# A change to a kernel

A Trainium2 kernel in raw Bass. Each change is traced through the code before it is run; then its result is given, and at the end why.

## The inputs

The reference program's inputs, by name, type and shape:

~~~text
x: float32 [2, 512, 128]
ctx_1024: float32 [2, 32, 128]
L0_attn_rms1_w: float32 [128]
L0_attn_rms2_w: float32 [128]
L0_attn_in_proj_w: float32 [128, 512]
L0_attn_conv_w: float32 [256, 1, 4]
L0_attn_conv_b: float32 [256]
L0_attn_x_proj_w: float32 [256, 96]
L0_attn_dt_proj_w: float32 [64, 256]
L0_attn_dt_proj_b: float32 [256]
L0_attn_A_log: float32 [256, 16]
L0_attn_D_skip: float32 [256]
L0_attn_out_proj_w: float32 [256, 128]
L0_attn_router_w: float32 [128, 8]
L0_attn_Wg: float32 [8, 128, 512]
L0_attn_Wu: float32 [8, 128, 512]
L0_attn_Wd: float32 [8, 512, 128]
L0_xattn_Wq: float32 [128, 128]
L0_xattn_Wkv: float32 [128, 256]
L0_xattn_Wo: float32 [128, 128]
L0_xattn_rel_bias: float32 [32, 16]
L0_ffn_Wqkv: float32 [6, 128, 3072]
L0_ffn_q_scale: float32 [6, 64]
L0_ffn_k_scale: float32 [6, 64]
L0_ffn_Wo: float32 [6, 1024, 128]
L0_ffn_ln_g: float32 [6, 128]
L0_ffn_ln_b: float32 [6, 128]
L0_ffn_W1: float32 [6, 128, 682]
L0_ffn_b1: float32 [6, 682]
L0_ffn_W2: float32 [6, 341, 128]
L0_ffn_b2: float32 [6, 128]
~~~

## The kernel

This version passes the check below. Parts that the changes do not touch are left out, as marked.

~~~python
import numpy as np
import concourse.bass as bass
from concourse import mybir
from contextlib import ExitStack
F32 = mybir.dt.float32
F32R = mybir.dt.float32r
BF16 = mybir.dt.bfloat16
ACT = mybir.ActivationFunctionType
ALU = mybir.AluOpType
AX = mybir.AxisListType.X
P = 128
BATCH = 2
SEQ = 512
DIM = 128
LAYERS = 6
HEADS = 16
DH = 64
WIN = 32
DT_RANK = 64
STATES = 16
EXPERTS = 8
KEYS = 32
BUCKETS = 32
SPAN = SEQ + KEYS
HID = int(DIM * 4 * 2 / 3)
QK_SCALE = 8.0
SS_SCALE = 65536.0
class Flow:
    def __init__(self, sem, per):
        self.sem = sem
        self.per = per
    def at(self, turn, n):
        return self.sem, turn * self.per + n
    def any(self, turn, n):
        return not isinstance(turn, int) or turn * self.per + n > 0
def at_layer(ap, turn):
    one = ap[bass.ds(turn, 1)]
    return one.rearrange("o p n -> (o p) n" if len(ap.shape) == 3 else "o p m n -> (o p) m n")
# ... lines 39 to 46 left out
def build_mamba(nc, ctx, x, h1, weights, d, C):
    def sb(name, shape, dt=F32):
        return ctx.enter_context(nc.sbuf_tensor("ma_" + name, shape, dt))
    def flow(name, per=0):
        return Flow(C["sems"].enter_context(nc.semaphore("ma_" + name)), per)
    ps = C["psum"]
# ... lines 53 to 79 left out
    DECAY, SPARE, SUM, B_BANK, C_BANK = (0, 1, 2), 3, 4, 6, 7
# ... lines 81 to 111 left out
    def _(pe):
        mm = nc.tensor.matmul
# ... lines 114 to 116 left out
        def convolved(b, k, bank):
            for i in range(4):
                last = mm(ps[:, bank, :], conv_w[:, i, k, :], hn[:, b, i:i + SEQ], start=(i == 0), stop=(i == 3))
# ... lines 120 to 122 left out
        def low_rank(b, bank):
            pe.wait_ge(silu_done.sem, 4 * b + 2)
            for k in range(2):
                last = mm(ps[:, bank, :], proj_w[:, k, :], xc[:, b, k, :], start=(k == 0), stop=(k == 1))
# ... lines 127 to 149 left out
        def out_proj(b):
            pe.wait_ge(gate_step.sem, 3 * b + 3)
            for k in range(2):
                last = mm(ps[:, SPARE, :], out_w[:, k, :], gated[:, b, k, :], start=(k == 0), stop=(k == 1))
# ... lines 154 to 206 left out
        A = nc.scalar.activation
# ... lines 208 to 280 left out
    def _(dv):
# ... lines 282 to 318 left out
        def gate(b):
# ... lines 320 to 388 left out
GATE, UP, DOWN = range(3)
class ExpertWeights:
    def __init__(self, nc, ctx, C):
        def sb(name, shape):
            return ctx.enter_context(nc.sbuf_tensor("mo_" + name, shape, F32))
        self.all = sb("w", [P, 2, 3, 4 * P])
# ... lines 395 to 399 left out
def build_moe(nc, ctx, x, h1, x1, weights, cross, d, C):
    def sb(name, shape, dt=F32):
        return ctx.enter_context(nc.sbuf_tensor("mo_" + name, shape, dt))
    def flow(name, per=0):
        return Flow(C["sems"].enter_context(nc.semaphore("mo_" + name)), per)
    ps = C["psum"]
# ... lines 406 to 411 left out
    G = [sb(f"gate{i}", [P, 8, EXPERTS]) for i in range(7)]
# ... lines 413 to 428 left out
    w_high_done, w_low_done = flow("w_high_done", 6), flow("w_low_done", 6)
    gate_done, up_done, silu_done = flow("gate_done", 16), flow("up_done", 16), flow("silu_done", 16)
# ... lines 431 to 466 left out
    def _(pe):
# ... lines 468 to 471 left out
        for tile in range(8):
            b, t0 = tile // 4, tile % 4 * 128
            pe.wait_ge(*hn_done.at(1, b + 1))
# ... lines 475 to 482 stand in the diff
            nc.tensor.matmul(out, w_hi, low, start=False, stop=False)
            return nc.tensor.matmul(out, w_lo, high, start=False, stop=stop)
        def down(turn, i):
            e, b = i // 2 % 2, i % 2
            pe.wait_ge(*hid_low_done.at(turn, 4 * i + 4))
            if wy_done.any(turn, i - 1):
                pe.wait_ge(*wy_done.at(turn, i - 1))
            for j in range(4):
                last = product(ps[:, 4 + b, :], DOWN, e, j, hid_high[:, 4 * b + j, :], hid_low[:, 4 * b + j, :], j == 0, j == 3)
            last.then_inc(down_done.sem, 1)
        def body(turn):
            for i in range(4):
# ... lines 495 to 499 left out
                for j in range(4):
# ... lines 501 to 510 left out
                    if is_turn(turn, 0) and n == 2:
                        pe.wait_ge(weight_done.sem, 1)
                        pe.wait_ge(cross.line_copied.sem, 2)
                        for tile in range(8):
                            last = nc.tensor.transpose(ps[0:EXPERTS, 6 + tile // 4, tile % 4 * P:tile % 4 * P + P], G[6][:, tile, :], C["ident"])
# ... lines 516 to 524 left out
    def _(ac):
        A = nc.scalar.activation
# ... lines 527 to 529 left out
        for b in range(2):
            ac.wait_ge(*ms_done.at(1, b + 1))
            A(rn[:, b, :], ps[:, b, :], ACT.Ln, bias=C["eps"]).then_inc(ln_done.sem, 1)
            ac.wait_ge(*ln_done.at(1, b + 1))
            A(rn[:, b, :], rn[:, b, :], ACT.Exp, scale=-0.5).then_inc(r_done.sem, 1)
        def weight_high(turn, e, k):
            ac.wait_ge(*weights.loaded[e % 2].at(turn, 48 * (1 + e // 2)))
            if down_done.any(turn, 2 * e - 2):
                ac.wait_ge(*down_done.at(turn, 2 * e - 2))
            A(w_high[:, e % 2, k, :], weights.all[:, e % 2, k, :], ACT.Copy).then_inc(w_high_done.sem, 1)
        for k in range(3):
            weight_high(0, 0, k)
        for b in range(2):
            ac.wait_ge(*hn_done.at(1, b + 1))
            A(hn_high[:, b, :], hn[:, b, :], ACT.Copy).then_inc(hn_high_done.sem, 1)
# ... lines 545 to 552 stand in the diff
            if down_done.any(turn, n // 4 - 1):
                ac.wait_ge(*down_done.at(turn, n // 4 - 1))
            A(hid_high[:, n % 8, :], hidden[:, n % 4, :], ACT.Copy).then_inc(hid_high_done.sem, 1)
        def body(turn):
            for n in range(16):
                ac.wait_ge(*gate_done.at(turn, n + 1))
                if hid_done.any(turn, n - 1):
# ... lines 560 to 586 left out
        at = [0]
# ... lines 588 to 656 left out
    def _(pool):
# ... lines 658 to 674 left out
        for b in range(2):
            nc.gpsimd.tensor_tensor(total[:, b, :], x[:, b, :], h1[:, b, :], ALU.add).then_inc(acc_done.sem, 1)
        all_turns(pool, body)
        accumulate(TURNS - 1, 3)
class CrossPlaces:
    LOADS = (("wq", "xwq", [P, P]), ("wk", "xwk", [P, P]), ("wv", "xwv", [P, P]), ("wo", "xwo", [P, P]), ("ctxT", "ctxT", [P, 2, 4, KEYS]),
             ("head_of", "head_of", [P, HEADS]), ("quarter", "quarter", [P, HEADS]))
    def __init__(self, nc, ctx, C):
        def sb(name, shape):
            return ctx.enter_context(nc.sbuf_tensor("cr_" + name, shape, F32))
        def flow(name):
# ... lines 686 to 702 stand in the diff
            sp.dma_start(self.place["bias"][:, tile], src).then_inc(self.bias_in.sem, 16)
def build_cross(nc, ctx, x1, x2, Y, places, stack, d, C):
    def sb(name, shape, dt=F32):
        return ctx.enter_context(nc.sbuf_tensor("cr_" + name, shape, dt))
    def flow(name, per=0):
        return Flow(C["sems"].enter_context(nc.semaphore("cr_" + name)), per)
    ps = C["psum"]
    wq, wk, wv, wo, ctxT, head_of, quarter, bias = (places.place[n] for n in ("wq", "wk", "wv", "wo", "ctxT", "head_of", "quarter", "bias"))
    qT = sb("qT", [P, 2, SEQ])
# ... lines 712 to 719 left out
    oT = sb("oT", [P, 2, SEQ])
# ... lines 721 to 725 left out
    q_done, q_copied, k_done, kbd_done, v_done, vbd_done = (flow(n) for n in ("q_done", "q_copied", "k_done", "kbd_done", "v_done", "vbd_done"))
# ... lines 727 to 735 left out
    def _(pe):
# ... lines 737 to 750 left out
        def turn(u):
# ... lines 752 to 755 left out
            for g in range(4):
                last = nc.tensor.transpose(ps[:, 2 + u % 2, 128 * g:128 * g + 128], pr[:, u % 3, 4 * g:4 * g + 4, :].rearrange("p h k -> p (h k)"), C["ident"])
            last.then_inc(t_done.sem, 1)
        def values(u):
# ... lines 760 to 762 left out
            for g in range(4):
                last = nc.tensor.matmul(ps[32 * g:32 * g + 32, 4 + b, t0:t0 + 128], vbd[:, b, 4 * g:4 * g + 4, :].rearrange("p h d -> p (h d)"),
# ... lines 765 to 787 left out
        A = nc.scalar.activation
# ... lines 789 to 810 left out
    def _(dv):
# ... lines 812 to 857 left out
        v.tensor_copy(Y[0:64, :, 0:SEQ], x2[0:64]).then_inc(placed.sem, 1)
        v.tensor_copy(Y[64:128, :, 1:], x2[64:128]).then_inc(placed.sem, 1)
    @block.gpsimd
    def _(pool):
        stack.clear(nc.gpsimd)
        for u in range(8):
            i = u % 2
            pool.wait_ge(rec_done.sem, u + 1)
            nc.gpsimd.tensor_tensor(pr[:, u % 3], pr[:, u % 3], ri[:, i, :].unsqueeze(2).to_broadcast([P, HEADS, KEYS]), ALU.mult).then_inc(norm_done.sem, 1)
class StackPlaces:
    def __init__(self, nc, ctx, C):
        def sb(name, shape):
# ... lines 870 to 891 stand in the diff
    def load_scale(self, sp, d, layer):
        sp.dma_start(self.rope_scale[:], at_layer(d["rope_scale"], layer)).then_inc(self.scale_in.sem, 16)
    def load_first(self, sp, d):
        sp.dma_start(self.table[:], d["rope"]).then_inc(self.table_in.sem, 16)
# ... lines 896 to 902 stand in the diff
            engine.memset(part, 0.0).then_inc(self.pads_zero.sem, 1)
def build_stack(nc, ctx, Y, places, spare, d, C):
    def sb(name, shape, dt=F32):
        return ctx.enter_context(nc.sbuf_tensor("st_" + name, shape, dt))
    def flow(name, per):
        return Flow(C["sems"].enter_context(nc.semaphore("st_" + name)), per)
    ps = C["psum"]
    QK_BANKS = ps[:, 0:2, :]
    V_BANK, NORM_BANK, SCORE_BANK, TURN_BANK = (ps[:, 2 + i, :] for i in range(4))
    OUT_BANK = [ps[:, 6, :], ps[:, 7, :]]
    UNITS, PARTS = 16, 8
    w_high, w_low = sb("w_high", [P, PARTS, 2 * P], F32R), sb("w_low", [P, PARTS, 2 * P], F32R)
    y_high, y_low = sb("y_high", [P, 2, SEQ], F32R), sb("y_low", [P, 2, SEQ], F32R)
    scaled = sb("scaled", [P, 2, 2, 2, SEQ])
# ... lines 917 to 928 stand in the diff
    rs = sb("rs", [P, 2, 8])
    ri = sb("ri", [P, 2, 8])
# ... lines 931 to 948 stand in the diff
        "qk_done", "sq_done", "sq_summed", "norm_done", "ln_done", "r_done", "rope_done"))
    product_done, add_done = flow("product_done", 2 * UNITS), flow("add_done", 2 * UNITS)
    v_done, v_copied = flow("v_done", UNITS), flow("v_copied", UNITS)
    score_done, mx_done, sub_done, exp_done, sum_done, rec_done, pn_done, t_done, o_copied, pv_done = (flow(n, UNITS) for n in (
        "score_done", "mx_done", "sub_done", "exp_done", "sum_done", "rec_done", "pn_done", "t_done", "o_copied", "pv_done"))
    pt_copied = flow("pt_copied", 2 * UNITS)
    wo_step = flow("wo_step", UNITS)
    res1_done, res2_done = flow("res1_done", 4), flow("res2_done", 4)
    stat_done, centre_step, rstd_step = flow("stat_done", 4), flow("centre_step", 6), flow("rstd_step", 6)
    up_done, gate_done, act_done, w2_step = flow("up_done", 12), flow("gate_done", 6), flow("act_done", 6), flow("w2_step", 6)
    ROWS = [P, P, HID - 2 * P]
    class Steps:
# ... lines 961 to 963 left out
        def unit(self, n):
            return (n >= 0 or not self.first) and (n < UNITS or not self.last)
        def resplit(self, job, stage):
            return stage == 3 and (job < 0 or not self.last)
        def stage(self, t):
            job, stage = t // 8 - 1, t % 8
# ... lines 970 to 973 left out
        for turn in range(1, LAYERS - 1):
# ... lines 975 to 978 left out
    def _(sp):
        def load_ffn(layer):
            sp.dma_start(w1[:], at_layer(d["w1"], layer)).then_inc(ffn_in.sem, 16)
            for j, rows in enumerate(ROWS):
                sp.dma_start(w2[0:rows, j, :], at_layer(d["w2"], layer)[j * P:j * P + rows, :]).then_inc(ffn_in.sem, 16)
            sp.dma_start(ffn_param[:], at_layer(d["ffn_param"], layer)).then_inc(ffn_in.sem, 16)
        def place_heads(s, h):
# ... lines 986 to 988 left out
            if score_done.any(s.turn, 2 * g - 2):
                sp.wait_ge(*score_done.at(s.turn, 2 * g - 2))
            for pair in range(2):
                for part in range(2):
                    if which == 0:
                        src, dst = 64 * pair, 64 * part
                        sp.dma_start(qT[dst:dst + 64, r, pair, :], turned[src:src + 64, h % 4, part, :]).then_inc(heads_in[r][pair].sem, 16)
                    else:
                        for head in range(2):
# ... lines 998 to 1005 stand in the diff
            turn = s.turn
# ... lines 1007 to 1013 stand in the diff
                    places.load_wo(sp, d, turn, 1)
                if t == 5:
                    if res2_done.any(turn, 0):
                        sp.wait_ge(*res2_done.at(turn, 0))
# ... lines 1018 to 1037 stand in the diff
        mm = nc.tensor.matmul
# ... lines 1039 to 1045 stand in the diff
                pe.wait_ge(*product_done.at(s.turn, 2 * h))
            for part in range(2):
                cols = slice(P * part, P * part + P)
                mm(ps[:, part, :], w_high[:, i, cols], y_high[:, b, :], start=True, stop=False)
                mm(ps[:, part, :], w_low[:, i, cols], y_high[:, b, :], start=False, stop=False)
                if i == 0 and part == 0:
                    pe.wait_ge(*y_low_done.at(s.turn, h // 8 + 1))
                last = mm(ps[:, part, :], w_high[:, i, cols], y_low[:, b, :], start=False, stop=True)
            last.then_inc(qk_done.sem, 1)
        def head_norm(s, h):
            pe.wait_ge(*sq_summed.at(s.turn, h + 1))
            if ln_done.any(s.turn, h):
# ... lines 1058 to 1072 stand in the diff
            r = g % 2
            pe.wait_ge(*heads_in[r][pair].at(s.turn, HEADS_IN * (g // 2) + HEADS_IN))
            if sub_done.any(s.turn, n):
                pe.wait_ge(*sub_done.at(s.turn, n))
            mm(SCORE_BANK, C["ident16"], C["mask16"], start=True, stop=False, skip_group_check=True)
            for odd in range(2):
                for i in range(2):
                    for tile in range(4):
                        t0 = P * tile + 64 * i + WIN * odd
                        rows = slice(WIN * tile, WIN * tile + WIN)
                        last = mm(SCORE_BANK[rows].rearrange("p (o h i k) -> p o h i k", o=2, h=2, i=2)[:, odd, :, i, :],
                                  qT[:, r, pair, t0:t0 + WIN], k_blocks[:, r, pair, :, t0:t0 + 64],
                                  start=False, stop=(odd == 1 and i == 1), skip_group_check=True)
            last.then_inc(score_done.sem, 1)
        def turn_probs(s, n):
            r = n % 2
            pe.wait_ge(*pn_done.at(s.turn, n + 1))
            if o_copied.any(s.turn, n):
                pe.wait_ge(*o_copied.at(s.turn, n))
            for j in range(4):
# ... lines 1093 to 1108 stand in the diff
            b, pair = n // 8 % 2, n % 8
            if n >= 0:
                pe.wait_ge(*wo_in[pair // 4].at(s.turn, 16))
            pe.wait_ge(*o_copied.at(s.turn, n + 1))
            mm(OUT_BANK[b], wo[:, pair, :], oT[:, n % 2, :], start=(pair == 0), stop=(pair == 7)).then_inc(wo_step.sem, 1)
        def mean(s, job):
            pe.wait_ge(*res1_done.at(s.turn, 2 * job + 2))
            mm(OUT_BANK[job % 2], C["mean_ones"], Y[:, job % 2, 0:SEQ], start=True, stop=True).then_inc(stat_done.sem, 1)
        def variance(s, job):
            pe.wait_ge(*rstd_step.at(s.turn, 3 * job + 1))
            mm(OUT_BANK[job % 2], C["mean_ones"], dsq[:], start=True, stop=True).then_inc(stat_done.sem, 1)
        def up_gate(s, t, job, j):
            if j == 0:
# ... lines 1122 to 1128 stand in the diff
            mm(bank[0:ROWS[j], :], w1[:, HID + P * j:HID + P * j + ROWS[j]], xn[:], start=True, stop=True).then_inc(up_done.sem, 1)
        def up_value(s, t, job, j):
# ... lines 1131 to 1137 stand in the diff
        def down(s, job):
            pe.wait_ge(*act_done.at(s.turn, 3 * job + 3))
            for j in range(3):
                mm(OUT_BANK[job % 2], w2[0:ROWS[j], j, :], act[0:ROWS[j], j, :], start=(j == 0), stop=(j == 2)).then_inc(w2_step.sem, 1)
        def body(s):
            for t in s.range:
                job, stage = s.stage(t)
                if stage == 1:
# ... lines 1146 to 1148 left out
                if s.unit(t + 4):
                    project(s, t + 4)
                if stage == 2:
                    up_value(s, t, job, 0)
                    up_value(s, t, job, 1)
                if stage == 3:
                    up_value(s, t, job, 2)
                if s.unit(t) and t >= 0:
# ... lines 1157 to 1164 stand in the diff
                    mean(s, job)
                if stage in (1, 2):
                    up_gate(s, t, job, 0 if stage == 1 else 2)
                if stage == 3:
                    down(s, job)
                if s.unit(t) and t >= 0:
                    values(s, t)
                if stage == 1:
# ... lines 1173 to 1176 left out
    def _(ac):
        A = nc.scalar.activation
# ... lines 1179 to 1191 left out
        def scale_table(s, which, ahead):
            ac.wait_ge(*scale_in.at(s.turn, 16 * ahead + 16))
            for part in range(2):
                col = 2 * which + part
                A(scaled[:, which, :, part, :], table[:, 2 * which:2 * which + 2, :], ACT.Copy, scale=rope_scale[:, col:col + 1]).then_inc(scaled_done.sem, 1)
        def copy_out(s, n):
            ac.wait_ge(*pv_done.at(s.turn, n + 1))
            if wo_step.any(s.turn, n - 1):
                ac.wait_ge(*wo_step.at(s.turn, n - 1))
            A(oT[:, n % 2, :], TURN_BANK, ACT.Copy).then_inc(o_copied.sem, 1)
        def copy_probs(s, n):
            r = n % 2
            ac.wait_ge(*t_done.at(s.turn, n + 1))
            for half in range(2):
# ... lines 1206 to 1223 stand in the diff
                if stage == 1:
                    ac.wait_ge(*stat_done.at(s.turn, 2 * job + 2))
                    if centre_step.any(s.turn, 3 * job):
                        ac.wait_ge(*centre_step.at(s.turn, 3 * job))
                    A(rstd[:], OUT_BANK[job % 2], ACT.Ln, bias=C["eps"]).then_inc(rstd_step.sem, 1)
                    ac.wait_ge(*rstd_step.at(s.turn, 3 * job + 2))
                    A(rstd[:], rstd[:], ACT.Exp, scale=-0.5).then_inc(rstd_step.sem, 1)
                if s.unit(t + 4):
                    square(s, t + 4)
                if t >= -1 and s.unit(t + 1):
                    n = t + 1
                    ac.wait_ge(*sub_done.at(s.turn, n + 1))
# ... lines 1236 to 1243 stand in the diff
                if t >= 0 and s.unit(t):
                    copy_out(s, t)
                if stage == 0:
                    ac.wait_ge(*centre_step.at(s.turn, 3 * job + 1))
                    if stat_done.any(s.turn, 2 * job):
                        ac.wait_ge(*stat_done.at(s.turn, 2 * job))
                    A(dsq[:], dx[:], ACT.Square).then_inc(rstd_step.sem, 1)
                if stage == 1:
# ... lines 1252 to 1261 left out
                if s.resplit(job, stage):
                    ac.wait_ge(*res2_done.at(s.turn, 2 * job + 2))
                    A(y_high[:, job % 2, :], Y[:, job % 2, 0:SEQ], ACT.Copy).then_inc(y_high_done.sem, 1)
        nc.scalar.preload_act_table_set("natural_log_exp_and_others")
        for b in range(2):
            A(y_high[:, b, :], Y[:, b, 0:SEQ], ACT.Copy).then_inc(y_high_done.sem, 1)
        ac.wait_ge(table_in.sem, 16)
# ... lines 1269 to 1272 left out
    @block.vector
    def _(dv):
        v = nc.vector
# ... lines 1276 to 1281 stand in the diff
            dv.wait_ge(*scaled_done.at(s.turn, 4 * (h // 16) + 2 * which + 2))
            if add_done.any(s.turn, 2 * h):
                dv.wait_ge(*add_done.at(s.turn, 2 * h))
            v.tensor_tensor(sin_part[:], QK_BANKS, scaled[:, which, 1], ALU.mult).then_inc(product_done.sem, 1)
            v.tensor_tensor(cos_part[:, which], QK_BANKS, scaled[:, which, 0], ALU.mult).then_inc(product_done.sem, 1)
        def normalise_heads(s, h):
# ... lines 1288 to 1290 left out
            for pair in range(2):
                if heads_in[g % 2][pair].any(s.turn, HEADS_IN * (g // 2)):
                    dv.wait_ge(*heads_in[g % 2][pair].at(s.turn, HEADS_IN * (g // 2)))
# ... lines 1294 to 1308 left out
        def centre(s, job):
# ... lines 1310 to 1314 left out
            v.tensor_tensor(dx[:], Y[:, job % 2, 0:SEQ], OUT_BANK[job % 2], ALU.subtract).then_inc(centre_step.sem, 1)
        def scale_centred(s, job):
            dv.wait_ge(*ffn_in.at(s.turn, 80 * (job + 1) if job < 1 else 80))
            dv.wait_ge(*rstd_step.at(s.turn, 3 * job + 3))
            if up_done.any(s.turn, 6 * job):
                dv.wait_ge(*up_done.at(s.turn, 6 * job))
            v.tensor_tensor(xn[:], dx[:], rstd[:], ALU.mult).then_inc(centre_step.sem, 1)
            dv.wait_ge(*centre_step.at(s.turn, 3 * job + 2))
            v.tensor_scalar(xn[:], xn[:], ffn_param[:, 0:1], ffn_param[:, 1:2], ALU.mult, ALU.add).then_inc(centre_step.sem, 1)
        def gated(s, job, j):
            rows = ROWS[j]
            dv.wait_ge(*gate_done.at(s.turn, 3 * job + j + 1))
# ... lines 1327 to 1333 stand in the diff
                job, stage = s.stage(t)
                n = t + 1
                if t >= -1 and s.unit(n):
# ... lines 1337 to 1339 left out
                    if sub_done.any(s.turn, n - 1):
# ... lines 1341 to 1378 left out
                if s.resplit(job, stage):
                    dv.wait_ge(*y_high_done.at(s.turn, job + 3))
                    v.tensor_tensor(y_low[:, job % 2, :], Y[:, job % 2, 0:SEQ], y_high[:, job % 2, :], ALU.subtract).then_inc(y_low_done.sem, 1)
        for b in range(2):
            dv.wait_ge(y_high_done.sem, b + 1)
            v.tensor_tensor(y_low[:, b, :], Y[:, b, 0:SEQ], y_high[:, b, :], ALU.subtract).then_inc(y_low_done.sem, 1)
        dv.wait_ge(pads_zero.sem, 3)
        high_weights(Steps(0, True, False), 0, 0)
        all_turns(dv, body)
# ... lines 1388 to 1395 stand in the diff
                    low_weights(s, t + 5, 0)
                h = t + 4
                if s.unit(h):
                    pool.wait_ge(*sq_done.at(s.turn, h + 1))
                    if norm_done.any(s.turn, h):
                        pool.wait_ge(*norm_done.at(s.turn, h))
                    nc.gpsimd.tensor_tensor(sq_sum[:], sq[:, 0, :], sq[:, 1, :], ALU.add).then_inc(sq_summed.sem, 1)
                if s.unit(h):
                    which = h % 2
                    pool.wait_ge(*product_done.at(s.turn, 2 * h + 2))
                    nc.gpsimd.tensor_tensor(cos_part[:, which, 0, :], cos_part[:, which, 0, :], sin_part[:, 1, :], ALU.subtract).then_inc(add_done.sem, 1)
                    nc.gpsimd.tensor_tensor(cos_part[:, which, 1, :], cos_part[:, which, 1, :], sin_part[:, 0, :], ALU.add).then_inc(add_done.sem, 1)
# ... lines 1408 to 1418 left out
def build_last_norm(nc, ctx, x2, Y, out, C):
    def sb(name, shape, dt=F32):
        return ctx.enter_context(nc.sbuf_tensor("la_" + name, shape, dt))
    ps = C["psum"]
# ... lines 1423 to 1426 left out
    sum_done = Flow(C["sems"].enter_context(nc.semaphore("la_sum_done")), 4)
    stored = Flow(C["sems"].enter_context(nc.semaphore("la_stored")), 32)
    s = C["norm"](2)
    def rows(b):
# ... lines 1431 to 1453 left out
    def _(dv):
        for b in range(2):
            for f in range(2):
                half = slice(64 * f, 64 * f + 64)
# ... lines 1458 to 1463 left out
def program(nc, d, out, probes=None):
    d = {**d, "line": nc.dram_tensor("bias_line", (HEADS, SPAN), F32).ap(),
         "gates": nc.dram_tensor("gate_rows", (EXPERTS, BATCH, SEQ), F32).ap()}
    with ExitStack() as ctx:
        def sb(name, shape, dt=F32):
            return ctx.enter_context(nc.sbuf_tensor(name, shape, dt))
        C = {"sems": ctx, "psum": ctx.enter_context(nc.psum_tensor("banks", [P, 8, 512], F32))}
        Y = sb("stream", [P, 2, SEQ + 1])
# ... lines 1472 to 1498 left out
        h1 = ctx.enter_context(nc.sbuf_tensor("h1", [P, 2, SEQ], F32))
        x1 = ctx.enter_context(nc.sbuf_tensor("x1", [P, 2, SEQ], F32))
        weights = ExpertWeights(nc, ctx, C)
        with ExitStack() as part:
            build_mamba(nc, part, x, h1, weights, d, C)
        probe("h1", h1, 1)
        cross = CrossPlaces(nc, ctx, C)
        with ExitStack() as part:
            build_moe(nc, part, x, h1, x1, weights, cross, d, C)
        probe("x1", x1, 2)
        stack = StackPlaces(nc, ctx, C)
        with ExitStack() as part:
# ... lines 1511 to 1517 stand in the diff
def stack_constants():
    half = np.arange(0, DH, 2, dtype=np.float32)
    inv_freq = (1.0 / np.float32(10000.0) ** (half / np.float32(DH))).astype(np.float32)
    t = np.arange(SEQ, dtype=np.float32)
    fr = t[:, None] * inv_freq[None, :]
    bs = (half + np.float32(0.4 * DH)) / np.float32(1.4 * DH)
    power = (t - SEQ // 2) / np.float32(WIN // 2)
# ... lines 1525 to 1535 left out
    return dict(rope=rope, c_mask16=mask, c_ident=np.eye(128, dtype=np.float32), c_ident16=np.eye(128).astype(np.dtype("bfloat16")),
                c_head_ones=ho, c_mean_ones=np.full((128, 128), 1 / 128, np.float32))
def stack_inputs(Wqkv, q_scale, k_scale, Wo, ln_g, ln_b, W1, b1, W2, b2):
    L = Wqkv.shape[0]
    w = Wqkv.reshape(L, 128, 3, 16, 64)
    pairs = lambda t: t.reshape(L, 128, 8, 128)
    w_qk = w[:, :, 0:2].reshape(L, 128, 2, 4, 4, 2, 32).transpose(0, 1, 3, 2, 5, 4, 6).reshape(L, 128, 8, 256)
    rs = np.stack([np.tile(x, (1, 4)) for x in (q_scale[:, 0:32], q_scale[:, 32:64], k_scale[:, 0:32], k_scale[:, 32:64])], -1)
    wo = np.ascontiguousarray(Wo.reshape(L, 8, 128, 128).transpose(0, 2, 1, 3))
    def cols(v):
# ... lines 1546 to 1552 stand in the diff
    xproj = A('x_proj_w')
    o = {}
    o['x'] = np.ascontiguousarray(i['x'].transpose(2, 0, 1))
    o['rms1'] = A('rms1_w')[:, None]; o['rms2'] = A('rms2_w')[:, None]
    o['in_w'] = A('in_proj_w').reshape(128, 4, 128)
    o['proj_w'] = blocks(np.concatenate([xproj[:, 0:64], xproj[:, 64:96], xproj[:, 64:96]], 1))
    o['taps'] = A('conv_w')[:, 0, :].T
    o['dt_w'] = np.concatenate([A('dt_proj_w'), A('dt_proj_b')[None]], 0).reshape(65, 2, 128)
# ... lines 1561 to 1571 left out
def buckets(rel):
    nb = 16
    out = (rel > 0).astype(np.int32) * nb
    rel = np.abs(rel)
# ... lines 1576 to 1589 left out
    return dict(pick=pick, order=np.ascontiguousarray(order), onehot=oh, head_of=ho, quarter=qu)
# ... lines 1591 to 1606 left out
~~~

## The check

Each version is built for the chip and then run in the instruction-level simulator with its race detector on. The run must end, and the outputs must be finite and agree with the reference within bounds. A version can fail by a data race, a semaphore race, a deadlock, NaN or inf, wrong values, a read of memory that it has not written, or a refusal by the build. The simulator fills memory that was never written with NaN and refuses most reads of bytes that still belong to an earlier tile.

## Change 1, to the kernel above

~~~diff
--- before.py
+++ after.py
@@ -475,8 +475,8 @@
             last = nc.tensor.matmul(ps[:, 6, 8 * tile:8 * tile + 8], hn[:, b, t0:t0 + 128], router[:], start=True, stop=True)
         last.then_inc(logit_done.sem, 1)
         pe.wait_ge(cross.line_in.sem, 32)
-        nc.tensor.matmul(ps[0:HEADS, 7, :], cross.rel[:], cross.onehot[:, 0:512], start=True, stop=True).then_inc(cross.line_done.sem, 1)
-        nc.tensor.matmul(ps[0:HEADS, 5, 0:SPAN - 512], cross.rel[:], cross.onehot[:, 512:SPAN], start=True, stop=True).then_inc(cross.line_done.sem, 1)
+        nc.tensor.matmul(ps[0:HEADS, 7, :], cross.rel[:], cross.onehot[0:BUCKETS, 0:512], start=True, stop=True).then_inc(cross.line_done.sem, 1)
+        nc.tensor.matmul(ps[0:HEADS, 5, 0:SPAN - 512], cross.rel[:], cross.onehot[0:BUCKETS, 512:SPAN], start=True, stop=True).then_inc(cross.line_done.sem, 1)
         def product(out, weight, e, j, high, low, start, stop):
             w_hi, w_lo = (w[:, e, weight, P * j:P * j + P] for w in (w_high, w_low))
             nc.tensor.matmul(out, w_hi, high, start=start, stop=False)
@@ -545,8 +545,8 @@
         ac.wait_ge(gate_step.sem, 2)
         A(G[1][:], G[0][:], ACT.Exp).then_inc(gate_step.sem, 1)
         ac.wait_ge(cross.line_done.sem, 2)
-        A(cross.line[:, 0:512], ps[0:HEADS, 7, :], ACT.Copy).then_inc(cross.line_copied.sem, 1)
-        A(cross.line[:, 512:SPAN], ps[0:HEADS, 5, 0:SPAN - 512], ACT.Copy).then_inc(cross.line_copied.sem, 1)
+        A(cross.line[0:HEADS, 0:512], ps[0:HEADS, 7, :], ACT.Copy).then_inc(cross.line_copied.sem, 1)
+        A(cross.line[0:HEADS, 512:SPAN], ps[0:HEADS, 5, 0:SPAN - 512], ACT.Copy).then_inc(cross.line_copied.sem, 1)
         nc.scalar.preload_act_table_set("silu_and_others")
         def hidden_high(turn, n):
             ac.wait_ge(*hid_done.at(turn, n + 1))
@@ -686,17 +686,17 @@
             return Flow(C["sems"].enter_context(nc.semaphore("cr_" + name)), 0)
         self.place = {name: sb(name, shape) for name, _, shape in self.LOADS}
         self.place["bias"] = sb("bias", [P, 4, HEADS, KEYS])
-        self.rel, self.onehot, self.line = sb("rel", [BUCKETS, HEADS]), sb("onehot", [BUCKETS, SPAN]), sb("line", [HEADS, SPAN])
+        self.rel, self.onehot, self.line = sb("rel", [BUCKETS, HEADS]), sb("onehot", [P, SPAN]), sb("line", [P, SPAN])
         self.loaded, self.line_in, self.line_done, self.line_copied, self.line_out, self.bias_in = (flow(n) for n in (
             "loaded", "line_in", "line_done", "line_copied", "line_out", "bias_in"))
     def load(self, sp, d):
         sp.dma_start(self.rel[:], d["rel"]).then_inc(self.line_in.sem, 16)
-        sp.dma_start(self.onehot[:], d["onehot"]).then_inc(self.line_in.sem, 16)
+        sp.dma_start(self.onehot[0:BUCKETS], d["onehot"]).then_inc(self.line_in.sem, 16)
         for name, src, _ in self.LOADS:
             sp.dma_start(self.place[name][:], d[src]).then_inc(self.loaded.sem, 16)
     def spread_bias(self, sp, d):
         sp.wait_ge(self.line_copied.sem, 2)
-        sp.dma_start(d["line"], self.line[:]).then_inc(self.line_out.sem, 16)
+        sp.dma_start(d["line"], self.line[0:HEADS]).then_inc(self.line_out.sem, 16)
         sp.wait_ge(self.line_out.sem, 16)
         for tile in range(4):
             src = bass.AP(d["line"].tensor, 128 * tile, [[1, P], [SPAN, HEADS], [1, KEYS]])
@@ -870,22 +870,21 @@
             return ctx.enter_context(nc.sbuf_tensor("st_" + name, shape, F32))
         def flow(name, per):
             return Flow(C["sems"].enter_context(nc.semaphore("st_" + name)), per)
-        self.w_raw, self.wv, self.wo = sb("w_raw", [P, 8, 2 * P]), sb("wv", [P, 8, P]), sb("wo", [P, 8, P])
+        self.w_raw, self.wv_raw, self.wo = sb("w_raw", [P, 8, 2 * P]), sb("wv_raw", [P, 4, 2 * P]), sb("wo", [P, 8, P])
         self.rope_scale, self.table = sb("rope_scale", [P, 4]), sb("table", [P, 4, SEQ])
         self.k_blocks = sb("k_blocks", [P, 2, 2, 2, WIN + SEQ])
         self.p_blocks = sb("p_blocks", [P, 2, 2, SEQ])
-        self.qT, self.vs = sb("qT", [P, 2, 2, SEQ]), sb("vs", [P, 2, 4, P])
+        self.qT, self.vs = sb("qT", [P, 2, 2, SEQ]), sb("vs", [P, 2, 4, 2 * P])
         self.proj_in = flow("proj_in", 32)
-        self.wv_in = [flow(f"wv_in_{i}", 16) for i in range(2)]
+        self.wv_in = flow("wv_in", 16)
         self.wo_in = [flow(f"wo_in_{i}", 16) for i in range(2)]
         self.scale_in = flow("scale_in", 16)
         self.table_in, self.pads_zero = flow("table_in", 0), flow("pads_zero", 0)
     def load_qk(self, sp, d, layer, half):
         pairs = slice(4 * half, 4 * half + 4)
         sp.dma_start(self.w_raw[:, pairs, :], at_layer(d["w_qk"], layer)[:, pairs, :]).then_inc(self.proj_in.sem, 16)
-    def load_v(self, sp, d, layer, half):
-        pairs = slice(4 * half, 4 * half + 4)
-        sp.dma_start(self.wv[:, pairs, :], at_layer(d["w_v"], layer)[:, pairs, :]).then_inc(self.wv_in[half].sem, 16)
+    def load_v(self, sp, d, layer):
+        sp.dma_start(self.wv_raw[:], at_layer(d["w_v"], layer)).then_inc(self.wv_in.sem, 16)
     def load_wo(self, sp, d, layer, half):
         pairs = slice(4 * half, 4 * half + 4)
         sp.dma_start(self.wo[:, pairs, :], at_layer(d["wo"], layer)[:, pairs, :]).then_inc(self.wo_in[half].sem, 16)
@@ -896,7 +895,8 @@
         self.load_scale(sp, d, 0)
         for half in range(2):
             self.load_qk(sp, d, 0, half)
-            self.load_v(sp, d, 0, half)
+            if half == 0:
+                self.load_v(sp, d, 0)
             self.load_wo(sp, d, 0, half)
     def clear(self, engine):
         for part in (self.vs[0:32, :, 0, :], self.k_blocks[:], self.p_blocks[:]):
@@ -917,12 +917,13 @@
     w1 = sb("w1", [P, 2 * HID])
     w2 = sb("w2", [P, 3, P])
     ffn_param = sb("ffn_param", [P, 9])
-    vn = sb("vn", [P, 2, 4, P])
+    vn = sb("vn", [P, 2, 4, 2 * P])
+    wv_high, wv_low = sb("wv_high", [P, 4, 2 * P], F32R), sb("wv_low", [P, 4, 2 * P], F32R)
     sq_sum = sb("sq_sum", [P, SEQ])
     rn = sb("rn", [P, 2, SEQ])
     turned = sb("turned", [P, 4, 2, SEQ])
     prob = sb("prob", [P, 2, 8, 64])
-    sin_part, sq, oT, blocks = spare
+    sin_part, sq, oT, blocks, rows4, gate = spare
     cos_part = blocks[:, 0:4, :].rearrange("p (w a) c -> p w a c", w=2)
     pn = blocks[:, 4:6, :].rearrange("p r (i k) -> p r i k", k=64)
     mx = sb("mx", [P, 2, 8])
@@ -931,18 +932,21 @@
     dx = sb("dx", [P, SEQ])
     dsq = sb("dsq", [P, SEQ])
     rstd = sb("rstd", [P, SEQ])
-    xn = sb("xn", [P, SEQ])
-    gate = sb("gate", [P, 2, SEQ])
-    act = sb("act", [P, 3, SEQ])
-    w_raw, wv, wo, rope_scale, table = places.w_raw, places.wv, places.wo, places.rope_scale, places.table
+    act, xn = rows4[:, 0:3, :], rows4[:, 3, :]
+    w_raw, wv_raw, wo, rope_scale, table = places.w_raw, places.wv_raw, places.wo, places.rope_scale, places.table
     k_blocks, p_blocks, qT, vs = places.k_blocks, places.p_blocks, places.qT, places.vs
-    proj_in, wv_in, wo_in, scale_in, table_in = places.proj_in, places.wv_in, places.wo_in, places.scale_in, places.table_in
+    proj_in, wo_in, scale_in, table_in = places.proj_in, places.wo_in, places.scale_in, places.table_in
     pads_zero = places.pads_zero
     ffn_in = flow("ffn_in", 80)
-    vs_in = [flow(f"vs_in_{i}", UNITS // 2 * 32) for i in range(2)]
+    vs_in = [flow(f"vs_in_{i}", UNITS // 4 * 32) for i in range(2)]
     HEADS_IN = 96
     heads_in = [[flow(f"heads_in_{i}_{j}", UNITS // 4 * HEADS_IN) for j in range(2)] for i in range(2)]
-    w_high_done, w_split = flow("w_high_done", PARTS), flow("w_split", PARTS)
+    SPLITS = PARTS + PARTS // 2
+    def qk_split(i):
+        return i + i // 2 + 1
+    def v_split(g):
+        return 3 * g + 3
+    w_high_done, w_split = flow("w_high_done", SPLITS), flow("w_split", SPLITS)
     y_high_done, y_low_done = flow("y_high_done", 2), flow("y_low_done", 2)
     scaled_done = flow("scaled_done", 4)
     qk_done, sq_done, sq_summed, norm_done, ln_done, r_done, rope_done = (flow(n, UNITS) for n in (
@@ -998,8 +1002,8 @@
                             src, dst = 64 * pair + 32 * head, 64 * part + 32 * head
                             sp.dma_start(k_blocks[dst:dst + 32, r, pair, head, WIN:], turned[src:src + 32, h % 4, part, :]).then_inc(heads_in[r][pair].sem, 16)
         def shift_values(s, n):
-            r = n % 2
-            sp.wait_ge(*v_copied.at(s.turn, n + 1))
+            r = n // 2 % 2
+            sp.wait_ge(*v_copied.at(s.turn, n + 2))
             sp.dma_start(vs[32:128, r, :, :], vn[0:96, r, :, :]).then_inc(vs_in[r].sem, 16)
             sp.dma_start(vs[0:32, r, 1:4, :], vn[96:128, r, 0:3, :]).then_inc(vs_in[r].sem, 16)
         def body(s):
@@ -1007,7 +1011,7 @@
             for t in s.range:
                 if t >= -3 and s.unit(t + 3):
                     place_heads(s, t + 3)
-                if t >= -1 and s.unit(t + 1):
+                if t >= -1 and t % 2 == 1 and s.unit(t + 1):
                     shift_values(s, t + 1)
                 if t == 0 and not s.first:
                     sp.wait_ge(*wo_step.at(turn, 0))
@@ -1018,20 +1022,14 @@
                     load_ffn(turn)
                 if not s.last:
                     if t == 3:
-                        sp.wait_ge(*w_split.at(turn, PARTS))
+                        sp.wait_ge(*w_split.at(turn, SPLITS))
                         for half in range(2):
                             places.load_qk(sp, d, turn + 1, half)
                         sp.wait_ge(*scaled_done.at(turn, 4))
                         places.load_scale(sp, d, turn + 1)
-                    if t == 11:
-                        sp.wait_ge(*v_done.at(turn, 12))
-                        places.load_v(sp, d, turn + 1, 0)
                     if t == 13:
                         sp.wait_ge(*wo_step.at(turn, 12))
                         places.load_wo(sp, d, turn + 1, 0)
-                    if t == 15:
-                        sp.wait_ge(*v_done.at(turn, 16))
-                        places.load_v(sp, d, turn + 1, 1)
         all_turns(sp, body)
     @block.tensor
     def _(pe):
@@ -1039,7 +1037,7 @@
         def project(s, h):
             b, i = h // 8 % 2, h % 8
             if h % 16 < 8:
-                pe.wait_ge(*w_split.at(s.turn, PARTS * (h // 16) + i + 1))
+                pe.wait_ge(*w_split.at(s.turn, SPLITS * (h // 16) + qk_split(i)))
             if i == 0:
                 pe.wait_ge(*y_high_done.at(s.turn, h // 8 + 1))
             if product_done.any(s.turn, 2 * h):
@@ -1058,15 +1056,21 @@
                 pe.wait_ge(*ln_done.at(s.turn, h))
             mm(NORM_BANK, C["head_ones"], sq_sum[:], start=True, stop=True).then_inc(norm_done.sem, 1)
         def project_v(s, n, job, stage):
-            b, pair = n // 8 % 2, n % 8
+            b, g, half = n // 8 % 2, n % 8 // 2, n % 2
             if v_copied.any(s.turn, n):
                 pe.wait_ge(*v_copied.at(s.turn, n))
             if stage in (2, 3):
                 pe.wait_ge(*act_done.at(s.turn, 3 * job + stage))
-            pe.wait_ge(*wv_in[pair // 4].at(s.turn, 16 * (n // 16) + 16))
-            for tile in range(4):
-                rows = slice(P * tile, P * tile + P)
-                last = mm(V_BANK[:, rows], Y[:, b, rows], wv[:, pair, :], start=True, stop=True)
+            if n % 16 < 8 and half == 0:
+                pe.wait_ge(*w_split.at(s.turn, SPLITS * (n // 16) + v_split(g)))
+            if n % 8 == 0:
+                pe.wait_ge(*y_low_done.at(s.turn, n // 8 + 1))
+            for i in range(2):
+                rows = slice(P * (2 * half + i), P * (2 * half + i) + P)
+                out = V_BANK[:, 2 * P * i:2 * P * i + 2 * P]
+                mm(out, y_high[:, b, rows], wv_high[:, g, :], start=True, stop=False)
+                mm(out, y_high[:, b, rows], wv_low[:, g, :], start=False, stop=False)
+                last = mm(out, y_low[:, b, rows], wv_high[:, g, :], start=False, stop=True)
             last.then_inc(v_done.sem, 1)
         def scores(s, n):
             g, pair = n // 2, n % 2
@@ -1093,16 +1097,17 @@
                 last = nc.tensor.transpose(TURN_BANK[:, P * j:P * j + P], pn[:, r, 2 * j:2 * j + 2, :].rearrange("p i k -> p (i k)"), C["ident"])
             last.then_inc(t_done.sem, 1)
         def values(s, n):
-            r = n % 2
-            pe.wait_ge(*vs_in[r].at(s.turn, 32 * (n // 2) + 32))
+            r, q = n % 2, n // 2 % 2
+            pe.wait_ge(*vs_in[q].at(s.turn, 32 * (n // 4) + 32))
             pe.wait_ge(*pt_copied.at(s.turn, 2 * n + 2))
             for j in range(4):
                 for odd in range(2):
                     for head in range(2):
                         rows = slice(64 * head, 64 * head + 64)
+                        cols = slice(P * r + 64 * head, P * r + 64 * head + 64)
                         at = P * (2 * odd + head) + WIN * j
                         last = mm(TURN_BANK[rows, P * j:P * j + P].rearrange("p (h o q) -> p h o q", h=2, q=WIN)[:, :, odd, :],
-                                  (vn if odd else vs)[:, r, j, rows], p_blocks[:, r, :, at:at + WIN],
+                                  (vn if odd else vs)[:, q, j, cols], p_blocks[:, r, :, at:at + WIN],
                                   start=True, stop=True)
             last.then_inc(pv_done.sem, 1)
         def out_proj(s, n):
@@ -1122,7 +1127,7 @@
                 pe.wait_ge(*ffn_in.at(s.turn, 80 * (job + 1) if job < 1 else 80))
                 pe.wait_ge(*centre_step.at(s.turn, 3 * job + 3))
             if j == 1:
-                pe.wait_ge(*v_copied.at(s.turn, min(t + 2, UNITS) if s.last else t + 2))
+                pe.wait_ge(*v_copied.at(s.turn, min(t + 3, UNITS) if s.last else t + 3))
             if j == 2:
                 pe.wait_ge(*act_done.at(s.turn, 3 * job + 1))
             bank = V_BANK if j == 1 else OUT_BANK[job % 2]
@@ -1131,7 +1136,7 @@
             if j < 2:
                 pe.wait_ge(*gate_done.at(s.turn, 3 * job + j + 1))
             else:
-                pe.wait_ge(*v_copied.at(s.turn, min(t + 1, UNITS) if s.last else t + 1))
+                pe.wait_ge(*v_copied.at(s.turn, min(t + 2, UNITS) if s.last else t + 2))
                 pe.wait_ge(*act_done.at(s.turn, 3 * job + 2))
             bank = OUT_BANK[job % 2] if j == 0 else V_BANK
             mm(bank[0:ROWS[j], :], w1[:, P * j:P * j + ROWS[j]], xn[:], start=True, stop=True).then_inc(up_done.sem, 1)
@@ -1157,8 +1162,8 @@
                     turn_probs(s, t)
                 if t >= 0 and s.unit(t - 1):
                     out_proj(s, t - 1)
-                if t >= -1 and s.unit(t + 1):
-                    project_v(s, t + 1, job, stage)
+                if t >= -2 and s.unit(t + 2):
+                    project_v(s, t + 2, job, stage)
                 if s.unit(t + 4):
                     head_norm(s, t + 4)
                 if stage == 0:
@@ -1206,18 +1211,19 @@
                 rows = slice(64 * half, 64 * half + 64)
                 A(p_blocks[rows, r, half, :], TURN_BANK[rows, :], ACT.Copy).then_inc(pt_copied.sem, 1)
         def copy_v(s, n):
-            r = n % 2
+            r, half = n // 2 % 2, n % 2
             ac.wait_ge(*v_done.at(s.turn, n + 1))
-            if pv_done.any(s.turn, n - 1):
-                ac.wait_ge(*pv_done.at(s.turn, n - 1))
-            if vs_in[r].any(s.turn, 32 * (n // 2)):
-                ac.wait_ge(*vs_in[r].at(s.turn, 32 * (n // 2)))
-            A(vn[:, r], V_BANK.rearrange("p (j f) -> p j f", f=P), ACT.Copy).then_inc(v_copied.sem, 1)
+            if half == 0:
+                if pv_done.any(s.turn, n - 2):
+                    ac.wait_ge(*pv_done.at(s.turn, n - 2))
+                if vs_in[r].any(s.turn, 32 * (n // 4)):
+                    ac.wait_ge(*vs_in[r].at(s.turn, 32 * (n // 4)))
+            A(vn[:, r, 2 * half:2 * half + 2, :], V_BANK.rearrange("p (j f) -> p j f", f=2 * P), ACT.Copy).then_inc(v_copied.sem, 1)
         def gelu(s, job, j):
             ac.wait_ge(*up_done.at(s.turn, 6 * job + (1, 2, 5)[j]))
             if act_done.any(s.turn, 3 * job + j // 2):
                 ac.wait_ge(*act_done.at(s.turn, 3 * job + j // 2))
-            A(gate[0:ROWS[j], j % 2, :], (V_BANK if j == 1 else OUT_BANK[job % 2])[0:ROWS[j], :], ACT.Gelu, bias=ffn_param[0:ROWS[j], 5 + j:6 + j]).then_inc(gate_done.sem, 1)
+            A(gate[j % 2][0:ROWS[j], :], (V_BANK if j == 1 else OUT_BANK[job % 2])[0:ROWS[j], :], ACT.Gelu, bias=ffn_param[0:ROWS[j], 5 + j:6 + j]).then_inc(gate_done.sem, 1)
         def body(s):
             for t in s.range:
                 job, stage = s.stage(t)
@@ -1236,8 +1242,8 @@
                     A(prob[:, n % 2], prob[:, n % 2], ACT.Exp, scale=QK_SCALE).then_inc(exp_done.sem, 1)
                 if s.unit(t) and t >= 0:
                     copy_probs(s, t)
-                if t >= -1 and s.unit(t + 1):
-                    copy_v(s, t + 1)
+                if t >= -2 and s.unit(t + 2):
+                    copy_v(s, t + 2)
                 if s.unit(t + 4):
                     logarithm(s, t + 4)
                     root(s, t + 4)
@@ -1276,6 +1282,12 @@
         def high_weights(s, i, ahead):
             dv.wait_ge(*proj_in.at(s.turn, 32 * ahead + 32))
             v.tensor_copy(w_high[:, i, :], w_raw[:, i, :]).then_inc(w_high_done.sem, 1)
+            if i % 2 == 1:
+                g = i // 2
+                dv.wait_ge(*places.wv_in.at(s.turn, 16 * ahead + 16))
+                if ahead:
+                    dv.wait_ge(*v_done.at(s.turn, 10 + 2 * g))
+                v.tensor_copy(wv_high[:, g, :], wv_raw[:, g, :]).then_inc(w_high_done.sem, 1)
         def rotate(s, h):
             which = h % 2
             dv.wait_ge(*sq_done.at(s.turn, h + 1))
@@ -1327,7 +1339,7 @@
             dv.wait_ge(*up_done.at(s.turn, 6 * job + (3, 4, 6)[j]))
             if w2_step.any(s.turn, 3 * job):
                 dv.wait_ge(*w2_step.at(s.turn, 3 * job))
-            v.scalar_tensor_tensor(act[0:rows, j, :], (OUT_BANK[job % 2] if j == 0 else V_BANK)[0:rows, :], ffn_param[0:rows, 2 + j:3 + j], gate[0:rows, j % 2, :],
+            v.scalar_tensor_tensor(act[0:rows, j, :], (OUT_BANK[job % 2] if j == 0 else V_BANK)[0:rows, :], ffn_param[0:rows, 2 + j:3 + j], gate[j % 2][0:rows, :],
                                    ALU.add, ALU.mult).then_inc(act_done.sem, 1)
         def body(s):
             for t in s.range:
@@ -1388,8 +1400,12 @@
     @block.gpsimd
     def _(pool):
         def low_weights(s, i, ahead):
-            pool.wait_ge(*w_high_done.at(s.turn, PARTS * ahead + i + 1))
+            pool.wait_ge(*w_high_done.at(s.turn, SPLITS * ahead + qk_split(i)))
             nc.gpsimd.tensor_tensor(w_low[:, i, :], w_raw[:, i, :], w_high[:, i, :], ALU.subtract).then_inc(w_split.sem, 1)
+            if i % 2 == 1:
+                g = i // 2
+                pool.wait_ge(*w_high_done.at(s.turn, SPLITS * ahead + v_split(g)))
+                nc.gpsimd.tensor_tensor(wv_low[:, g, :], wv_raw[:, g, :], wv_high[:, g, :], ALU.subtract).then_inc(w_split.sem, 1)
         def body(s):
             for t in s.range:
                 if s.first and t + 5 < PARTS:
@@ -1511,7 +1527,8 @@
             build_cross(nc, part, x1, x2, Y, cross, stack, d, C)
         probe("x2", x2, 3)
         with ExitStack() as part:
-            spare = (x[:], h1[:], x1[:], weights.all[:].rearrange("p e g c -> p (e g) c"))
+            spare = (x[:], h1[:], x1[:], weights.all[:].rearrange("p e g c -> p (e g) c"), cross.place["bias"][:].rearrange("p t h k -> p t (h k)"),
+                     (cross.onehot[:, 0:SEQ], cross.line[:, 0:SEQ]))
             build_stack(nc, part, Y, stack, spare, d, C)
         with ExitStack() as part:
             build_last_norm(nc, part, x2, Y, out, C)
@@ -1546,7 +1563,7 @@
         o = np.zeros((L, 384), v.dtype); o[:, :HID] = v
         return list(o.reshape(L, 3, 128).transpose(1, 0, 2))
     prm = np.stack([ln_g, ln_b, *cols(b1[:, :HID]), *cols(b1[:, HID:]), b2], -1)
-    return dict(w_qk=w_qk, w_v=pairs(w[:, :, 2]), rope_scale=np.ascontiguousarray(rs), wo=wo, w1=W1, w2=W2, ffn_param=np.ascontiguousarray(prm))
+    return dict(w_qk=w_qk, w_v=w[:, :, 2].reshape(L, 128, 4, 256), rope_scale=np.ascontiguousarray(rs), wo=wo, w1=W1, w2=W2, ffn_param=np.ascontiguousarray(prm))
 def front_inputs(i):
     A = lambda n: i['L0_attn_' + n]
     blocks = lambda v: np.stack([v[0:128], v[128:256]], 1)
~~~

### Trace

1. The hunks, in order.
   - Moe PE and ACT: `onehot[0:BUCKETS, ...]` and `line[0:HEADS, ...]` are sliced. `CrossPlaces` widens both tensors to 128 partitions, and its DMAs are sliced to match.
   - `StackPlaces`: `wv` becomes `wv_raw` [P,4,256], `vs` doubles, `wv_in` becomes one semaphore with 16 per turn, and `load_v` loses its `half` argument. The first load calls it once.
   - `build_stack` buffers: `vn` doubles and `wv_high`/`wv_low` are new. `xn`, `act` and `gate` move to `spare`. `vs_in` has 128 per turn and `SPLITS` is 12.
   - SP: `shift_values` handles two units at a time. The `t == 3` wait becomes `SPLITS`, and the `t == 11` and `t == 15` blocks go.
   - PE: `project` waits, `project_v` in split products one step earlier, `values` columns, and the V_BANK waits of `up_gate`/`up_value`.
   - ACT: `copy_v` and `gelu`. DVE: `high_weights` and `gated`. Pool: `low_weights`. `program`: `spare`. Host: the `w_v` layout.

2. Cross tensors. `rel` has 32 partitions and `onehot[0:BUCKETS]` has 32, so the contraction agrees. The line's writers and the DMA source all use partitions 0 to 15. Nothing reads the unwritten partitions under those names in the printed lines. This closes.

3. Space. `vs` and `vn` grow by 4096 bytes each, and `wv_high` and `wv_low` add 8192 bytes. `xn` + `gate` + `act` give back 2048 + 4096 + 6144 = 12288 bytes. The net is +4096 bytes per partition in the stack part. `onehot` and `line` keep 2176 bytes of free dimension. Left-out allocations prevent a full total.

4. Spare storage. `bias` is [P,4,16,32], which rearranges to [P,4,512], so `act` takes rows 0 to 2 and `xn` row 3. `gate[j % 2]` gives 512 columns of `onehot` or `line`. `gelu` writes `[0:ROWS[j]]` before `gated` reads the same rows behind `gate_done`. No NaN enters from the unwritten partitions.

5. Host layout. `w[:, :, 2]` is [L,128,16,64], reshaped to [L,128,4,256]: four heads, or two pairs, per group. In `values`, `cols` starts at `P * r + 64 * head` with r = n % 2, which picks pair n inside group n//2. This agrees.

6. V products. For n = 0, half 0, i = 0 and 1 write columns 0:256 and 256:512 of V_BANK for token tiles 0 and 1. For n = 1 the tokens are tiles 2 and 3. `copy_v` places them at `vn[:, r, 2 * half:2 * half + 2, :]`. Does the second `start=True` damage the first group? The first group is already finished at i = 1. Clearing has_written bits leaves data alone, as the Trainium skill's PSUM page says. This closes.

7. Ring counts. `shift_values` runs at t = -1, 1, ..., 13 for n = 0, 2, ..., 14, and -1 % 2 is 1 in Python. Each r gets four pairs of DMAs, 4 * 32 = 128, matching `UNITS // 4 * 32`. It waits for `v_copied` n + 2, so both halves are present. `values` at n = 0 and 3 needs 32, at n = 4 needs 64, at n = 15 needs 128.
   - Overwriting `vn` at even n waits for `pv_done` n - 2, which covers units through n - 3, the last users of that slot. `vs_in` 32 * (n // 4) covers the earlier shift. At n = 4 these are 2 and 32.
   - PE at t issues `project_v(t + 2)` before `values(t)`. It needs `v_copied` t + 2, which ACT gives in its trip t - 1. There is no cycle.

8. FFN use of V_BANK. `up_gate` j = 1 follows `project_v(t + 2)` and waits for `v_copied` t + 3. `up_value` at stage 2 or 3 is before it in the trip if j is 1 or 2; j = 1 waits for `gate_done`, and j = 2 waits for t + 2. Both shifts match the one-step advance.

9. Split counts. Each odd i adds one V split. `qk_split(i)` for i = 0..7 gives 1, 2, 4, 5, 7, 8, 10, 11, and `v_split(g)` gives 3, 6, 9, 12. The total of 12 equals `SPLITS`. Replacing `wv_high` group g for the next layer waits for `v_done` 10 + 2g. Its last user is unit 9 + 2g, whose count is 10 + 2g, so the reuse is guarded.

10. Who supplies the next layer's `wv_raw`? The old SP body had `places.load_v(sp, d, turn + 1, 0)` at t = 11 and `..., 1)` at t = 15. Both are deleted. The new body at `t == 3` holds only
    `places.load_qk(sp, d, turn + 1, half)`
    and `places.load_scale(sp, d, turn + 1)`. At `t == 13` it loads `wo`. The hunk header goes from 20 to 14 lines, exactly the six deleted, so no load was moved there.

11. Could a left-out line make the load? `load_v` now takes `(self, sp, d, layer)`. The passing version required `half`, and unchanged unseen calls would still carry it and fail to match. The only printed call that fits is `self.load_v(sp, d, 0)` under `if half == 0`. No other printed line increments `wv_in`: its whole-run total is 16.

12. Who waits for more? `high_weights` at odd i has
    `dv.wait_ge(*places.wv_in.at(s.turn, 16 * ahead + 16))`.
    Turn 0, ahead 0 needs 16, which is met. Turn 0, ahead 1 needs 0 * 16 + 32 = 32, with only 16 ever arriving. DVE stops there after `w_high[:, 1, :]`.
    The ahead = 1 call sites are left out, so is the wait reached? PE decides it without them. `project` at t = 14 of turn 0 takes h = 18, i = 2, and waits for `w_split` at 12 * 1 + `qk_split(2)` = 12 + 4 = 16. Reaching 16 requires the next layer's `wv_low` group 0. In Pool this waits for `w_high_done` 12 + `v_split(0)` = 15, the copy that DVE cannot issue. If the ahead calls were absent, PE would still lack its count. Either way nothing releases it.

13. Could a different fault come earlier? In turn 0 the first-layer `wv_raw` is loaded, split and used in order. `wv_raw` is not overwritten at all, so no race arises on it. Stale weights would give wrong values only if the wait passed, and it does not.

14. Forecast. Rings, banks, group counts and the borrowed storage close. The small space growth cannot be totalled. The certain fault is the missing `load_v` for layers 1 to 5: DVE waits for `wv_in` 32 in the first turn while it stays at 16, then Pool and PE stall behind it. The run should end as a deadlock.

Verdict before the run: it deadlocks (chance of passing: 2 in 100).

### Result

The version deadlocked.

~~~text
DeadlockException: Deadlock detected!
simulate(): machine quiescent with 11 timeline(s) still parked — deadlock:
  The program has branches, so an instruction said to be still to come may never run.
  Core 0: DVE is stuck at I-13115 (EventSemaphore, just before kernel.py:1290): st_wv_in (Sem176) is 16 and must be >= 32. Everything found on this core that adds to it has run; SP I-2917 (DMACopy, kernel.py:887) is the last in program order.
  Core 0: PL is stuck at I-15692 (TensorTensor, kernel.py:1422): st_product_done (Sem222) is 24 and must be >= 26. DVE I-13123 (TensorTensor, kernel.py:1297) would add 1, but comes 5 instructions after I-13115, where DVE is stuck; 167 more instructions would add to it.
  Core 0: ACT is stuck at I-10944 (EventSemaphore, just before kernel.py:1206): st_pv_done (Sem235) is 8 and must be >= 9. PE I-4949 (Matmult, kernel.py:1109) would add 1, but comes 17 instructions after I-4931, where PE is stuck; 87 more instructions would add to it.
  Core 0: PE is stuck at I-4931 (Matmult, kernel.py:1121): st_res1_done (Sem238) is 0 and must be >= 2. DVE I-13118 (TensorTensor, kernel.py:1313) would add 1, but comes 2 instructions after I-13115, where DVE is stuck; 23 more instructions would add to it.
  Core 0: SP is stuck at I-3425 (EventSemaphore, just before kernel.py:999): st_rope_done (Sem221) is 12 
~~~

## Trying a fix

Steps 10 to 12 found this fault: `st_wv_in` stays at 16 while DVE needs 32, and SP's last increment is the first-layer `load_v`. PE stops at `mean`, wanting `st_res1_done` 2, earlier than step 12's `project`. SP must load each next layer once the last `wv_raw` reader has finished.

~~~diff
--- before.py
+++ after.py
@@ -1026,4 +1026,5 @@
                         for half in range(2):
                             places.load_qk(sp, d, turn + 1, half)
+                        places.load_v(sp, d, turn + 1)
                         sp.wait_ge(*scaled_done.at(turn, 4))
                         places.load_scale(sp, d, turn + 1)
~~~

The added load follows the wait for `w_split` 12, so DVE and Pool have finished reading `wv_raw`; its 16 brings `wv_in` to 32 for turn 0 and adds 16 per turn. It comes before `scaled_done` is awaited and takes no new space. The `v_done` guards 10, 12, 14 and 16 should be reachable. The risk is a second fault in later turns, hidden until now in the V ring or the borrowed storage; recounting them finds none. Chance of passing: 90 in 100.

The patched version passed the check.

The run confirms that the one added load ends the deadlock and that the later layers agree with the reference, so no second fault in the V ring or the borrowed storage showed; the patched version was not run on a chip. The patch cures the fault and gives up no part of the change. It adds no wait: the load uses the `w_split` wait already at `t == 3`. Every other per-layer load that is printed is still issued for the later layers. The call sites with `ahead` = 1 are left out, so the run, and not the printed lines, shows that the `v_done` guards can be met.

## Why change 1 failed

The rule comes from the code and message: a wait above the sum of all increments that will run never ends. Before the change, the blocks at `t == 11` and `t == 15` loaded `wv` for each later layer, each behind its own `v_done` wait, and so kept `wv_in` level with its waits. A chip would hang too (not run); the Trainium skill's page on debugging hangs names unsatisfiable semaphore waits as a cause.

The trace in hindsight. The forecast of a deadlock was right, and by the real cause. Steps 10 to 12 decided it and hold: the deleted loads, the total of 16 and the required 32.

Step 12 left the `ahead` = 1 call sites open and used a later PE wait, `w_split` 16 at t = 14, as a fallback. The message settles that DVE does reach the wait, and PE stopped earlier, so the fallback was not what the run met. Step 11's doubt about an unseen load is settled by the count of 16. Step 3's open space total is settled for this check by the build, which produced a program. The patched version's pass agrees with steps 7 to 9, whose ring, bank and split counts also had to serve the later layers.

To carry over. When a change merges, moves or deletes loads or other increments, total what each semaphore still receives over all layers and compare it with the largest wait. Where a later layer still needs a load, check that one is still issued for it, ordered after the last read of the buffer it overwrites.
